# A change to a kernel

A Trainium2 kernel in raw Bass for eight cores. Each change is traced through the code before it is run; then its result is given, and at the end why.

## The inputs

From the reference program:

~~~python
kernel_name = 'mk_macaron_d1_jaxref_1024_5a7643'
def setup_inputs(seed: int = 0):
    np.random.seed(seed)
    _w = jnp.asarray
    def _L0_attn_setup():
        import jax, jax.numpy as jnp
        import numpy as np
        D_MODEL = 1024
        N_HEAD = 16
        HEAD_DIM = D_MODEL // N_HEAD
        LN_EPS = 1e-05
        def _split_heads(y, B, T):
            return y.reshape(B, T, N_HEAD, HEAD_DIM).transpose(1, 0, 2, 3)
        def _layernorm(y, gamma, beta):
            mu = jnp.mean(y, axis=-1, keepdims=True)
            var = jnp.mean(jnp.square(y - mu), axis=-1, keepdims=True)
            return (y - mu) * jax.lax.rsqrt(var + LN_EPS) * gamma + beta
        key = jax.random.key(seed)
        ks = jax.random.split(key, 8)
        B, T = (2, 2048)
        s = 1.0 / np.sqrt(D_MODEL)
        x = jax.random.normal(ks[0], (B, T, D_MODEL), dtype=jnp.float32)
        Wq = jax.random.uniform(ks[1], (D_MODEL, D_MODEL), jnp.float32, -s, s)
        Wk = jax.random.uniform(ks[2], (D_MODEL, D_MODEL), jnp.float32, -s, s)
        Wv = jax.random.uniform(ks[3], (D_MODEL, D_MODEL), jnp.float32, -s, s)
        Wg = jax.random.uniform(ks[4], (D_MODEL, D_MODEL), jnp.float32, -s, s)
        Wo = jax.random.uniform(ks[5], (D_MODEL, D_MODEL), jnp.float32, -s, s)
        gamma = jnp.ones((D_MODEL,), jnp.float32)
        beta = jnp.zeros((D_MODEL,), jnp.float32)
        return {'x': x, 'Wq': Wq, 'Wk': Wk, 'Wv': Wv, 'Wg': Wg, 'Wo': Wo, 'gamma': gamma, 'beta': beta}
    _L0_attn_in = _L0_attn_setup()
    def _L0_ffn_setup():
        import jax, jax.numpy as jnp
        import numpy as np
        DIM = 1024
        def _reference_tuple_inner(x, W_r, W_k, W_v, mu_r, mu_k):
            B, T, C = x.shape
            x_prev = jnp.concatenate([jnp.zeros((B, 1, C), x.dtype), x[:, :-1, :]], axis=1)
            xr = mu_r * x + (1.0 - mu_r) * x_prev
            xk = mu_k * x + (1.0 - mu_k) * x_prev
            r = jax.nn.sigmoid(jnp.einsum('btc,dc->btd', xr, W_r))
            k = jnp.einsum('btc,dc->btd', xk, W_k)
            k_act = jnp.square(jax.nn.relu(k))
            out = r * jnp.einsum('btc,dc->btd', k_act, W_v)
            new_state = x[:, -1, :]
            return (out, new_state)
        key = jax.random.key(seed)
        ks = jax.random.split(key, 6)
        B, T, C = (8, 2048, DIM)
        x = jax.random.normal(ks[0], (B, T, C), dtype=jnp.float32)
        s = 1.0 / np.sqrt(C)
        W_r = jax.random.uniform(ks[1], (C, C), jnp.float32, -s, s)
        W_k = jax.random.uniform(ks[2], (C, C), jnp.float32, -s, s)
        W_v = jax.random.uniform(ks[3], (C, C), jnp.float32, -s, s)
        mu_r = jax.random.uniform(ks[4], (C,), jnp.float32)
        mu_k = jax.random.uniform(ks[5], (C,), jnp.float32)
        return {'x': x, 'W_r': W_r, 'W_k': W_k, 'W_v': W_v, 'mu_r': mu_r, 'mu_k': mu_k}
    _L0_ffn_in = _L0_ffn_setup()
    _d = {
        "L0_attn_x": _L0_attn_in["x"],
        "L0_attn_Wq": _L0_attn_in["Wq"],
        "L0_attn_Wk": _L0_attn_in["Wk"],
        "L0_attn_Wv": _L0_attn_in["Wv"],
        "L0_attn_Wg": _L0_attn_in["Wg"],
        "L0_attn_Wo": _L0_attn_in["Wo"],
        "L0_attn_gamma": _L0_attn_in["gamma"],
        "L0_attn_beta": _L0_attn_in["beta"],
        "L0_ffn_W_r": _L0_ffn_in["W_r"],
        "L0_ffn_W_k": _L0_ffn_in["W_k"],
        "L0_ffn_W_v": _L0_ffn_in["W_v"],
        "L0_ffn_mu_r": _L0_ffn_in["mu_r"],
        "L0_ffn_mu_k": _L0_ffn_in["mu_k"],
    }
    _x0 = _d["L0_attn_x"]
    _d["L0_attn_x"] = jax.random.normal(jax.random.fold_in(jax.random.key(seed), 1), (32, 2048, 1024), dtype=_x0.dtype)
    del _x0
    return _d
~~~

## The kernel

This version passes the check below. Parts that the changes do not touch are left out, as marked.

~~~python
import numpy as np
import concourse.bass as bass
import concourse.mybir as mybir
from concourse.bass_utils import run_bass_kernel_spmd
F32 = mybir.dt.float32
BF16 = mybir.dt.bfloat16
AF = mybir.ActivationFunctionType
ALU = mybir.AluOpType
NCORES = 8
B_PER_CORE = 4
T = 2048
D = 1024
NJ = 8
NG = 16
TW = 512
CT = 128
UP = 130
W_NAMES = ["wr", "wkf", "wvf", "wq", "wk", "wv", "wg", "wo"]
NSTEP = 3 * NG
A0, F2 = NG, 2 * NG
NN = NG * NJ
def is_attn(i):
    return A0 <= i < F2
def lx(i):
    if i <= 17:
        return i
    return 2 * i - 17 if i <= 33 else i + 16
def ly(a):
    return 18 + 2 * a
def ffn_units():
    n, out = 0, {}
    for i in range(NSTEP):
        if not is_attn(i):
            for kind in ("K", "R", "O", "V") if i == F2 else ("K", "R", "V"):
                for m in range(NJ):
                    out[i, kind, m] = n
                    n += 1
    return out
def extras(N):
    a, j = N // NJ, N % NJ
    if j < 4:
        return [("V", NJ * a + 2 * j), ("V", NJ * a + 2 * j + 1)]
    if a >= 1:
        return [("O", NJ * (a - 1) + 2 * (j - 4)), ("O", NJ * (a - 1) + 2 * (j - 4) + 1)]
    return []
def attn_units():
    out = {("G", 0): 0}
    n = 1
    for N in range(NN):
        for key in [("Q", N), ("K", N)] + ([("G", N + 1)] if N + 1 < NN else []) + extras(N):
            out[key] = n
            n += 1
    return out
FU = ffn_units()
AU = attn_units()
FU1 = FU[A0 - 1, "V", NJ - 1] + 1
AU_LAST = [max(n for n in AU.values() if n % 3 == b) // 3 + 1 for b in range(3)]
def tile(j):
    return slice(TW * j, TW * j + TW)
def bt(ap):
    return ap.rearrange("p (b t) -> p b t", b=4)
def build_program():
    nc = bass.Bass("TRN2", target_bir_lowering=False)
    d_x = nc.dram_tensor("x", [NG, NJ, 128, TW], F32, kind="ExternalInput").ap()
    d_w = {n: nc.dram_tensor(n, [D, D], F32, kind="ExternalInput").ap() for n in W_NAMES}
    d_vecs = nc.dram_tensor("vecs", [128, 64], F32, kind="ExternalInput").ap()
    d_maskf = nc.dram_tensor("maskf", [128, 256], F32, kind="ExternalInput").ap()
    d_o = nc.dram_tensor("o", [NG, NJ, 128, TW], F32, kind="ExternalOutput").ap()
    d_x1 = nc.dram_tensor("x1", [NG, NJ, 128, TW], F32, kind="Internal").ap()
    d_x2 = nc.dram_tensor("x2", [NG, NJ, 128, TW], F32, kind="Internal").ap()
    d_ws = {n: nc.dram_tensor(n + "_s", [128, NJ * D], BF16, kind="Internal").ap()
            for n in ["wr", "wkf", "wvf", "wo"]}
    def at(name, width, dtype, offset, parts=128):
        return nc.alloc_sbuf_tensor_at("s_" + name, [parts, width], dtype, offset=offset)
    KB = 1024
    BASE = 16512
    FW = BASE
    AW = FW + 48 * KB
    SH = AW + 80 * KB
    W = [{}, {}]
    for n, name in enumerate(["wkf", "wr", "wvf"]):
        W[0][name] = at("W_" + name, NJ * D, BF16, FW + 16 * KB * n)
    for n, name in enumerate(["wv", "wg", "wq", "wk", "wo"]):
        W[0][name] = at("W_" + name, NJ * D, BF16, AW + 16 * KB * n)
    for n, name in enumerate(["wkf", "wr", "wvf"]):
        W[1][name] = at("W2_" + name, NJ * D, BF16, AW + 16 * KB * n)
    wo_raw = at("wo_raw", NJ * D, BF16, AW + 32 * KB)
    xres = at("xres", NJ * TW, F32, AW + 64 * KB)
    V = at("V", 4 * D, BF16, FW)
# ... lines 90 to 118 left out
    U = at("U", 4 * NJ * UP, BF16, o)
# ... lines 120 to 131 left out
    vecs = at("vecs", 64, F32, o + 512)
# ... lines 133 to 141 left out
    xk, kact, sg = [xk1, xk2], [kact1, kact2], [s1, s2]
    xn, yraw = [xn0, xn1], [yraw0, yraw1]
    Uv = U[:].rearrange("p (r t) -> p r t", t=UP)
    P = [nc.alloc_psum_tensor(f"P{b}", [128, 512], F32) for b in range(8)]
    PS0, PS1, PY, PH, PL = P[3], P[4], P[5], P[6], P[7]
    PSS = [PS0, PS1]
# ... lines 148 to 154 left out
    s_w = [{n: sem(f"w{p}_landed_{n}") for n in names}
           for p, names in enumerate([["wkf", "wr", "wvf", "wq", "wk", "wv", "wg", "wo"], ["wkf", "wr", "wvf"]])]
    s_wst = {n: sem("w_stored_" + n) for n in ["wkf", "wr", "wvf", "wo"]}
    s_wo_raw = sem("wo_raw_landed")
    s_wo_sc = sem("wo_scaled")
# ... lines 160 to 173 left out
    v_cen, v_app = sem("x_centred"), sem("x_normed")
    v_yc, v_yn = sem("y_centred"), sem("y_normed")
    t_k, t_r, t_v = sem("mm_ffn_k"), sem("mm_ffn_r"), sem("mm_ffn_v")
    v_carry, v_d, v_xk, v_xr = sem("carry_ready"), sem("d_ready"), sem("xk_ready"), sem("xr_ready")
    v_kact, v_x = sem("kact_ready"), sem("x_updated")
    t_q, t_kk, t_g, t_vt, t_o = sem("mm_q"), sem("mm_k"), sem("mm_g"), sem("mm_vt"), sem("mm_o")
# ... lines 180 to 186 left out
    s_kt = [sem(f"kT_landed_{s}") for s in range(3)]
    mur1 = lambda j: vecs[:, 32 + j:33 + j]
    muk1 = lambda j: vecs[:, 40 + j:41 + j]
    def phase(i):
        return 0 if i < A0 else 1
    def fidx(i):
        return i if i < A0 else i - NG
    def xsrc(i):
        return (d_x, d_x1, d_x2)[i // NG][i % NG]
    with nc.Block() as block:
        @block.sync
        def sync(e):
            e.dma_start(out=vecs[:, 0:32], in_=d_vecs[:, 0:32]).then_inc(s_vecs, 16)
            def load(i, h):
                e.dma_start(out=xres[:, 2048 * h:2048 * h + 2048].rearrange("p (j w) -> p j w", j=4),
                            in_=xsrc(i)[4 * h:4 * h + 4].rearrange("j p w -> p j w")).then_inc(s_xr[h], 16)
            def ffn(i):
                F = fidx(i)
                dst = (d_x1 if i < A0 else d_o)[i % NG]
                for h in range(2):
                    e.wait_ge(v_x, 4 * F + 2 * h + 2)
                    e.dma_start(out=dst[4 * h:4 * h + 4].rearrange("j p w -> p j w"),
                                in_=xres[:, 2048 * h:2048 * h + 2048].rearrange("p (j w) -> p j w", j=4)
                                ).then_inc(s_xo[h], 16)
                if i + 1 < NSTEP and not is_attn(i + 1):
                    for h in range(2):
                        e.wait_ge(s_xo[h], 16 * (F + 1))
                        load(i + 1, h)
            for h in range(2):
                load(0, h)
            for n in ["wkf", "wr", "wvf"]:
                e.wait_ge(s_w[0][n], 16)
                e.dma_start(out=d_ws[n], in_=W[0][n][:]).then_inc(s_wst[n], 16)
            for i in range(A0):
                ffn(i)
                if i == 4:
                    e.wait_ge(s_wo_sc, 8)
                    e.dma_start(out=d_ws["wo"], in_=wo_raw[:]).then_inc(s_wst["wo"], 16)
            for h in range(2):
                e.wait_ge(s_xo[h], 16 * NG)
            e.wait_ge(s_wst["wo"], 16)
            e.dma_start(out=W[0]["wo"][:], in_=d_ws["wo"]).then_inc(s_w[0]["wo"], 16)
            for N in range(NN):
                n = AU["K", N]
                e.wait_ge(evA[n % 3], n // 3 + 1)
                if N >= 3:
                    e.wait_ge(t_y, N - 2)
                e.dma_start(out=bt(kT[N % 3][:]), in_=k_[N % 3][:], transpose=True).then_inc(s_kt[N % 3], 16)
                if N == NN - 4:
                    e.wait_ge(t_vt, NN)
                    e.wait_ge(s_wst["wkf"], 16)
                    e.dma_start(out=W[1]["wkf"][:], in_=d_ws["wkf"]).then_inc(s_w[1]["wkf"], 16)
            e.wait_ge(t_g, NN)
            e.wait_ge(s_wst["wr"], 16)
            e.dma_start(out=W[1]["wr"][:], in_=d_ws["wr"]).then_inc(s_w[1]["wr"], 16)
            e.wait_ge(t_q, NN)
            e.wait_ge(s_wst["wvf"], 16)
            e.dma_start(out=W[1]["wvf"][:], in_=d_ws["wvf"]).then_inc(s_w[1]["wvf"], 16)
            e.wait_ge(t_o, NN)
            for s in range(4):
# ... lines 247 to 257 left out
        def gpsimd(e):
            def wload(name, dst, s):
                e.dma_start(out=dst.rearrange("p (i e) -> p i e", i=NJ),
                            in_=d_w[name].rearrange("(i p) e -> p i e", p=128)).then_inc(s, 16)
            def xbload(i):
                for h in range(2):
                    if i > 0:
                        e.wait_ge(v_app, 4 * (i - 1) + 2 * h + 2)
                    if i >= F2:
                        for s in range(4):
                            e.wait_ge(s_xao[s], 16 * 2 * (i - F2 + 1))
                    elif i >= A0:
                        e.wait_ge(s_xo[h], 16 * (i - A0 + 1))
                    e.dma_start(out=xb[:, 2048 * h:2048 * h + 2048].rearrange("p (j w) -> p j w", j=4),
                                in_=xsrc(i)[4 * h:4 * h + 4].rearrange("j p w -> p j w")).then_inc(s_xb[h], 16)
            def xaload(z):
                if z >= 4:
                    e.wait_ge(s_xao[z % 4], 16 * (z // 4))
                e.dma_start(out=xa[z % 4][:], in_=d_x1[z // NJ, z % NJ]).then_inc(s_xa[z % 4], 16)
            def xastore(z):
                if z // NJ == NG - 1:
                    n = FU[F2, "O", z % NJ]
                    e.wait_ge(evF[n % 6], n // 6 + 1)
                else:
                    n = AU["O", z]
                    e.wait_ge(evA[n % 3], n // 3 + 1)
                e.dma_start(out=d_x2[z // NJ, z % NJ], in_=xa[z % 4][:]).then_inc(s_xao[z % 4], 16)
            xbload(0)
            wload("wkf", W[0]["wkf"], s_w[0]["wkf"])
            e.dma_start(out=mask[:], in_=d_maskf[:, 0:128]).then_inc(s_mask, 16)
            e.dma_start(out=ident[:], in_=d_maskf[:, 128:256]).then_inc(s_ident, 16)
            wload("wr", W[0]["wr"], s_w[0]["wr"])
            wload("wvf", W[0]["wvf"], s_w[0]["wvf"])
            xbload(1)
            for i in range(A0):
                xbload(i + 2)
                if i == 0:
                    wload("wo", wo_raw, s_wo_raw)
                elif i <= 3:
                    name = ("wk", "wv", "wg")[i - 1]
                    wload(name, W[0][name], s_w[0][name])
                elif i == 6:
                    e.wait_ge(s_wst["wo"], 16)
                    wload("wq", W[0]["wq"], s_w[0]["wq"])
            e.wait_ge(t_v, NJ * NG)
            for n in ["wkf", "wr", "wvf"]:
                e.wait_ge(s_wst[n], 16)
            for z in range(4):
                xaload(z)
            for a in range(NG):
                if a >= 1:
                    for m in range(NJ):
                        z = NJ * (a - 1) + m
                        xastore(z)
                        if m >= 1:
                            xaload(z + 3)
                        if m == 5:
                            xbload(A0 + a + 2)
                    xaload(NJ * a + 3)
                else:
                    xbload(A0 + a + 2)
            for m in range(NJ):
                z = NJ * (NG - 1) + m
# ... lines 321 to 323 left out
            for i in range(F2, NSTEP - 2):
                xbload(i + 2)
        @block.tensor
        def tensor(e):
            def mm(*args, **kw):
                return e.matmul(*args, skip_group_check=True, **kw)
            def col(wt, k, m):
                return wt[:, D * k + 128 * m:D * k + 128 * m + 128]
            def stats(L, src, squares, s_src, src0, s_squares, squares0):
                if L > 0:
                    e.wait_ge(a_rs, L)
                for j in range(NJ):
                    e.wait_ge(s_squares, squares0 + j + 1)
                    if s_src is not None:
                        e.wait_ge(s_src[j // 4], src0)
                    mm(PL[0:1, :], onesneg[:], src[:, tile(j)], start=(j == 0), stop=(j == NJ - 1))
                    i = mm(PL[64:65, :], onespos[:], squares[:, tile(j)], start=(j == 0), stop=(j == NJ - 1),
                           tile_position=(0, 64))
                i.then_inc(t_stat, 1)
            def xstats(i):
                stats(lx(i), xb, xsq, s_xb, 16 * (i + 1), a_xsq, NJ * i)
            def ystats(a):
                stats(ly(a), yraw[a % 2], ysq, None, 0, v_ysq, NJ * a)
            def bcast_mean(L):
                e.wait_ge(a_ems, L + 1)
                e.wait_ge(v_var, L + 1)
                mm(PL[:, :], ones1b[:], ems[:, :], start=True, stop=True).then_inc(t_fb1, 1)
            def bcast_rstd(L):
                e.wait_ge(a_ep_row, L + 1)
                e.wait_ge(a_nm, L + 1)
                mm(PL[:, :], ones1b[:], eps_[:, :], start=True, stop=True).then_inc(t_fb2, 1)
            def fbank(i, kind, m):
                n = FU[i, kind, m]
                if n >= 6:
                    e.wait_ge(evF[n % 6], n // 6)
                if FU1 <= n < FU1 + 6:
                    if n % 6 < 3:
                        e.wait_ge(evA[n % 6], AU_LAST[n % 6])
                    elif n % 6 < 5:
                        e.wait_ge(v_st, 2 * NN)
                    else:
                        e.wait_ge(a_y, NN)
                return P[n % 6]
            def ffn_k(i, m):
                F, wt = fidx(i), W[phase(i)]["wkf"]
                if m == 0 and F % NG == 0:
                    e.wait_ge(s_w[phase(i)]["wkf"], 16)
                p = fbank(i, "K", m)
                for k in range(NJ):
                    if m == 0:
                        e.wait_ge(v_xk, NJ * F + k + 1)
                    n = mm(p[:, :], col(wt, k, m), xk[phase(i)][:, tile(k)], start=(k == 0), stop=(k == NJ - 1))
                n.then_inc(t_k, 1)
            def ffn_r(i, m):
                F, wt = fidx(i), W[phase(i)]["wr"]
                if m == 0 and F % NG == 0:
                    e.wait_ge(s_w[phase(i)]["wr"], 16)
                p = fbank(i, "R", m)
                for k in range(NJ):
                    if m == 0:
                        e.wait_ge(v_xr, NJ * F + k + 1)
                    n = mm(p[:, :], col(wt, k, m), xr[:, tile(k)], start=(k == 0), stop=(k == NJ - 1))
                n.then_inc(t_r, 1)
            def ffn_v(i, m):
                F, wt = fidx(i), W[phase(i)]["wvf"]
                if m == 0 and F % NG == 0:
                    e.wait_ge(s_w[phase(i)]["wvf"], 16)
                p = fbank(i, "V", m)
                for k in range(NJ):
                    if m == 0:
                        e.wait_ge(v_kact, NJ * F + k + 1)
                    n = mm(p[:, :], col(wt, k, m), kact[phase(i)][:, tile(k)], start=(k == 0), stop=(k == NJ - 1))
                n.then_inc(t_v, 1)
            def ffn(i):
                nxt = i + 1 < NSTEP
                for m in range(NJ):
                    ffn_k(i, m)
                    if nxt and m == 0:
                        xstats(i + 1)
                    elif nxt and m == 2:
                        bcast_mean(lx(i + 1))
                    elif nxt and m == 4:
                        bcast_rstd(lx(i + 1))
                for m in range(NJ):
                    ffn_r(i, m)
                if i == 2:
                    e.wait_ge(s_wo_raw, 16)
                    e.wait_ge(s_betab, 1)
                    e.wait_ge(a_rs, lx(i + 1) + 1)
                    for m in range(NJ):
                        for k in range(NJ):
                            n = mm(PL[:, 4 * m:4 * m + 1], col(wo_raw, k, m), betab[:, k:k + 1],
                                   start=(k == 0), stop=(k == NJ - 1))
                    n.then_inc(s_wob_mm, 1)
                for m in range(NJ):
                    ffn_v(i, m)
            def abank(kind, idx):
                n = AU[kind, idx]
                if n >= 3:
                    e.wait_ge(evA[n % 3], n // 3)
                else:
                    e.wait_ge(evF[n], FU1 // 6)
                return P[n % 3]
            def proj(kind, N, w, signal):
                a, j = N // NJ, N % NJ
                if j == 0:
                    e.wait_ge(v_app, 4 * (A0 + a) + 4)
                if N == 0:
                    e.wait_ge(s_w[0][w], 16)
                p = abank(kind, N)
                for k in range(NJ):
                    n = mm(p[:, :], col(W[0][w], k, j), xn[a % 2][:, tile(k)], start=(k == 0), stop=(k == NJ - 1))
                n.then_inc(signal, 1)
            def v_tile(z):
                a, n, b = z // NJ, (z % NJ) // 4, z % 4
                if z == 0:
                    e.wait_ge(s_w[0]["wv"], 16)
                p = abank("V", z)
                for k in range(NJ):
                    i = mm(p[:, :], xn[a % 2][:, TW * k + 128 * b:TW * k + 128 * b + 128],
                           W[0]["wv"][:, D * k + 512 * n:D * k + 512 * n + 512], start=(k == 0), stop=(k == NJ - 1))
                i.then_inc(t_vt, 1)
            def o_tile(z):
                a, m = z // NJ, z % NJ
                if z == 0:
                    e.wait_ge(s_w[0]["wo"], 16)
                if m == 0:
                    e.wait_ge(v_yn, 4 * a + 4)
                p = abank("O", z) if a < NG - 1 else fbank(F2, "O", m)
                for k in range(NJ):
                    n = mm(p[:, :], col(W[0]["wo"], k, m), yraw[a % 2][:, tile(k)], start=(k == 0), stop=(k == NJ - 1))
                n.then_inc(t_o, 1)
# ... lines 456 to 473 left out
            def outputs(N):
# ... lines 475 to 483 left out
                for b in range(4):
                    for hh in range(2):
                        v0 = D * b + 128 * j + 64 * hh
                        i = mm(PY[64 * hh:64 * hh + 64, 128 * b:128 * b + 128], V[:, v0:v0 + 64],
                               st[N % 2][hh][:, 128 * b:128 * b + 128], start=(b == 0), stop=False,
                               tile_position=(0, 64 * hh))
                i.then_inc(t_yi, 1)
                e.wait_ge(v_hp, N + 1)
                e.wait_ge(s_kt[N % 3], 16 * (N // 3 + 1))
                if a < NG - 1:
                    if N > 0:
                        e.wait_ge(v_h, N)
                    mm(PH[:, :], ident[:], hp[N % 3][:], start=True, stop=False)
                    for b in range(4):
                        i = mm(PH[:, 128 * b:128 * b + 128], kT[N % 3][:, 128 * b:128 * b + 128],
                               V[:, D * b + 128 * j:D * b + 128 * j + 128], start=False, stop=(b == 3))
                    i.then_inc(t_h, 1)
                e.wait_ge(t_yi, N + 1)
                for b in range(4):
                    i = mm(PY[:, 128 * b:128 * b + 128], hp[N % 3][:, 128 * b:128 * b + 128],
                           q[N % 3][:, 128 * b:128 * b + 128], start=False, stop=(b == 3))
                i.then_inc(t_y, 1)
            e.wait_ge(s_memset, 7)
            xstats(0)
            bcast_mean(0)
            bcast_rstd(0)
            for i in range(A0):
                ffn(i)
            for n in ["wkf", "wr", "wvf"]:
                e.wait_ge(s_wst[n], 16)
            proj("G", 0, "wg", t_g)
            e.wait_ge(s_ident, 16)
            for N in range(NN):
                a, j = N // NJ, N % NJ
                L = ly(a - 1) if j == 2 else lx(A0 + a + 1)
                ln = (j == 2 and a >= 1) or j == 4
                if ln and j == 2:
                    ystats(a - 1)
                elif ln:
                    xstats(A0 + a + 1)
                proj("Q", N, "wq", t_q)
                if N >= 1:
                    scores(N - 1)
                proj("K", N, "wk", t_kk)
                if ln:
                    bcast_mean(L)
                if N >= 2:
                    outputs(N - 2)
                if N + 1 < NN:
                    proj("G", N + 1, "wg", t_g)
                if ln:
                    bcast_rstd(L)
                for kind, z in extras(N):
                    if kind == "V":
# ... lines 538 to 541 left out
            scores(NN - 1)
            ffn_k(i, 0)
            outputs(NN - 2)
            ffn_k(i, 1)
            outputs(NN - 1)
            ffn_k(i, 2)
            ffn_k(i, 3)
            ystats(NG - 1)
            ffn_k(i, 4)
# ... lines 551 to 569 left out
        def scalar(e):
            def squares(i, j):
                if j % 4 == 0:
                    e.wait_ge(s_xb[j // 4], 16 * (i + 1))
                if j == 0 and i > 0:
                    e.wait_ge(t_stat, lx(i - 1) + 1)
                e.activation(xsq[:, tile(j)], xb[:, tile(j)], AF.Square).then_inc(a_xsq, 1)
            def ln_mean(L):
                e.wait_ge(t_stat, L + 1)
                e.copy(ems[:, :], PL[0:1, :]).then_inc(a_ems, 1)
                e.activation(msq[:, :], PL[0:1, :], AF.Square).then_inc(a_sq, 1)
            def ln_rstd(L):
                e.wait_ge(v_var, L + 1)
                e.activation(msq[:, :], msq[:, :], AF.Ln, bias=epsb[:]).then_inc(a_ln, 1)
                e.wait_ge(a_ln, L + 1)
                e.activation(eps_[:, :], msq[:, :], AF.Exp, scale=-0.5).then_inc(a_ep_row, 1)
            def ln_nm(L, s_before, before):
                if before:
                    e.wait_ge(s_before, before)
                e.wait_ge(t_fb1, L + 1)
                e.copy(nm[:], PL[:, :]).then_inc(a_nm, 1)
            def ln_rs(L):
                e.wait_ge(t_fb2, L + 1)
                e.copy(rs[:], PL[:, :]).then_inc(a_rs, 1)
            def relu(i, m):
                F, n = fidx(i), FU[i, "K", m]
                e.wait_ge(t_k, NJ * F + m + 1)
                if NJ * F + m >= 2:
                    e.wait_ge(v_kact, NJ * F + m - 1)
                e.activation(kr[m % 2][:], P[n % 6][:, :], AF.Relu).then_inc(evF[n % 6], 1)
            def sigmoid(i, m):
                F, n = fidx(i), FU[i, "R", m]
                e.wait_ge(t_r, NJ * F + m + 1)
                if m == 0 and F > 0:
                    e.wait_ge(v_x, 4 * F)
                e.activation(sg[phase(i)][:, tile(m)], P[n % 6][:, :], AF.Sigmoid).then_inc(evF[n % 6], 1)
            def ffn(i):
                nxt = i + 1 < NSTEP
                L = lx(i + 1) if nxt else None
                relu(i, 0)
                if nxt:
                    ln_mean(L)
                relu(i, 1)
                if nxt:
                    ln_rstd(L)
                relu(i, 2)
                if nxt:
                    ln_nm(L, v_app, 4 * (i + 1))
                relu(i, 3)
                relu(i, 4)
                if nxt:
                    ln_rs(L)
                for m in range(5, NJ):
                    relu(i, m)
                for m in range(NJ):
                    sigmoid(i, m)
                if i == 2:
                    e.wait_ge(s_wob_mm, 1)
                    e.copy(wob[:], PL[:, 0:32].rearrange("p (m c) -> p m c", c=4)[:, :, 0]).then_inc(s_wob, 1)
                if i + 2 < NSTEP:
                    for j in range(NJ):
                        squares(i + 2, j)
            def decays(N):
                e.wait_ge(v_M, N + 1)
# ... lines 634 to 647 left out
            def g_evac(N):
                n = AU["G", N]
                e.wait_ge(t_g, N + 1)
                if N > 0:
                    e.wait_ge(a_A, N)
                e.activation(la[:], P[n % 3][:, :], AF.Exp, scale=-1.0).then_inc(evA[n % 3], 1)
                e.wait_ge(evA[n % 3], n // 3 + 1)
                e.activation(la[:], la[:], AF.Ln, bias=oneb[:]).then_inc(a_la, 1)
            def v_evac(z):
                a, half, b = z // NJ, (z % NJ) // 4, z % 4
                n = AU["V", z]
                e.wait_ge(t_vt, z + 1)
                if b == 0 and a > 0:
                    e.wait_ge(t_y, NJ * (a - 1) + 4 * half + 4)
                e.copy(V[:, D * b + 512 * half:D * b + 512 * half + 512], P[n % 3][:, :]).then_inc(evA[n % 3], 1)
            def y_evac(N):
                a, j = N // NJ, N % NJ
                e.wait_ge(t_y, N + 1)
                if a >= 2 and j == 0:
                    e.wait_ge(t_o, NJ * (a - 1))
                e.copy(yraw[a % 2][:, tile(j)], PY[:, :]).then_inc(a_y, 1)
            e.wait_ge(s_vecs, 16)
            e.copy(betab[:], vecs[:, 24:32]).then_inc(s_betab, 1)
            e.wait_ge(s_memset, 7)
            for j in range(NJ):
                squares(0, j)
            ln_mean(0)
            ln_rstd(0)
            ln_nm(0, None, 0)
            ln_rs(0)
            for j in range(NJ):
                squares(1, j)
            for i in range(A0):
                ffn(i)
            g_evac(0)
            for N in range(NN):
                a, j = N // NJ, N % NJ
                L = ly(a - 1) if j == 2 else lx(A0 + a + 1)
                ln = (j == 2 and a >= 1) or j == 4
                decays(N)
                if N >= 1 and extras(N - 1) and extras(N - 1)[1][0] == "V":
                    v_evac(extras(N - 1)[1][1])
                if ln:
                    ln_mean(L)
                if ln:
                    ln_rstd(L)
                if N >= 2:
                    y_evac(N - 2)
                if ln and j == 2:
                    ln_nm(L, v_app, 4 * (A0 + a) + 4)
                elif ln:
                    ln_nm(L, v_yn, 4 * a)
                if N + 1 < NN:
                    g_evac(N + 1)
                if ln:
                    ln_rs(L)
                if extras(N) and extras(N)[0][0] == "V":
                    v_evac(extras(N)[0][1])
                if j < 4 and a >= 1:
                    squares(A0 + a + 1, 2 * j)
                    squares(A0 + a + 1, 2 * j + 1)
            i = F2
            L = ly(NG - 1)
            relu(i, 0)
            y_evac(NN - 2)
            relu(i, 1)
            y_evac(NN - 1)
            relu(i, 2)
            relu(i, 3)
            ln_mean(L)
            relu(i, 4)
            ln_rstd(L)
            relu(i, 5)
            ln_nm(L, v_app, 4 * (i + 1))
# ... lines 722 to 727 left out
            L = lx(i + 1)
# ... lines 729 to 737 left out
        def vector(e):
            def var(L):
                e.wait_ge(a_sq, L + 1)
                e.tensor_tensor(msq[:, :], PL[64:65, :], msq[:, :], ALU.subtract).then_inc(v_var, 1)
            def two(buf, p):
                return buf[:, 1024 * p:1024 * p + 1024].rearrange("p (r w) -> p r w", r=2)
            def row(buf):
                return buf[:].unsqueeze(1).to_broadcast([128, 2, TW])
            def x_centre(i, p):
                if p == 0:
                    e.wait_ge(a_nm, lx(i) + 1)
                e.tensor_tensor(two(xb, p), two(xb, p), row(nm), ALU.add).then_inc(v_cen, 1)
            def u_carry(i):
                e.tensor_copy(Uv[:, :, 1], Uv[:, :, UP - 1]).then_inc(v_carry, 1)
            def u_norm(i, p):
                if p == 0:
                    e.wait_ge(a_rs, lx(i) + 1)
                    if fidx(i) > 0:
                        e.wait_ge(v_carry, fidx(i))
                e.wait_ge(v_cen, 4 * i + p + 1)
                e.tensor_tensor(Uv[:, 8 * p:8 * p + 8, 2:UP].rearrange("p (j b) t -> p j b t", b=4),
                                two(xb, p).rearrange("p j (b t) -> p j b t", b=4),
                                row(rs).rearrange("p j (b t) -> p j b t", b=4), ALU.mult).then_inc(v_app, 1)
            def u_diff(i, p):
                e.wait_ge(v_app, 4 * i + p + 1)
                e.tensor_tensor(dd[:, 1024 * p:1024 * p + 1024].rearrange("p (r t) -> p r t", t=CT),
                                Uv[:, 8 * p:8 * p + 8, 2:UP], Uv[:, 8 * p:8 * p + 8, 1:UP - 1],
                                ALU.subtract).then_inc(v_d, 1)
            def mix_k(i, j):
                e.wait_ge(v_d, 4 * fidx(i) + j // 2 + 1)
                e.scalar_tensor_tensor(bt(xk[phase(i)][:, tile(j)]), bt(dd[:, tile(j)]), muk1(j),
                                       Uv[:, 4 * j:4 * j + 4, 2:UP], ALU.mult, ALU.add).then_inc(v_xk, 1)
            def mix_r(i, j):
                e.scalar_tensor_tensor(bt(xr[:, tile(j)]), bt(dd[:, tile(j)]), mur1(j),
                                       Uv[:, 4 * j:4 * j + 4, 2:UP], ALU.mult, ALU.add).then_inc(v_xr, 1)
            def square_k(i, m):
                n = FU[i, "K", m]
                e.wait_ge(evF[n % 6], n // 6 + 1)
                e.tensor_tensor(kact[phase(i)][:, tile(m)], kr[m % 2][:], kr[m % 2][:], ALU.mult).then_inc(v_kact, 1)
            def gate(i, m):
                F, n = fidx(i), FU[i, "V", m]
                e.wait_ge(t_v, NJ * F + m + 1)
                if m == 0:
                    r = FU[i, "R", NJ - 1]
                    e.wait_ge(evF[r % 6], r // 6 + 1)
                if m % 2 == 0 and 4 * F + m // 2 > 0:
                    e.wait_ge(v_x, 4 * F + m // 2)
                e.scalar_tensor_tensor(tr[:, tile(m % 2)], P[n % 6][:, :], 0.5, sg[phase(i)][:, tile(m)],
                                       ALU.mult, ALU.mult).then_inc(evF[n % 6], 1)
            def residual(i, p):
                F = fidx(i)
                if p % 2 == 0:
                    e.wait_ge(s_xr[p // 2], 16 * (F + 1))
                for m in (2 * p, 2 * p + 1):
                    n = FU[i, "V", m]
                    e.wait_ge(evF[n % 6], n // 6 + 1)
                e.tensor_tensor(xres[:, 1024 * p:1024 * p + 1024], xres[:, 1024 * p:1024 * p + 1024], tr[:],
                                ALU.add).then_inc(v_x, 1)
            def x_norm(i, p):
                if p == 0:
                    e.wait_ge(a_rs, lx(i) + 1)
                e.wait_ge(v_cen, 4 * i + p + 1)
                e.tensor_tensor(two(xn[i % 2], p), two(xb, p), row(rs), ALU.mult).then_inc(v_app, 1)
            def ffn_tail(i):
                ffn_next = i + 1 < NSTEP and not is_attn(i + 1)
                if ffn_next:
                    for p in range(4):
                        u_norm(i + 1, p)
                    for p in range(4):
                        u_diff(i + 1, p)
                    for j in range(NJ):
                        mix_k(i + 1, j)
                elif i + 1 < NSTEP:
                    for p in range(4):
                        x_norm(i + 1, p)
                for p in range(4):
                    gate(i, 2 * p)
                    gate(i, 2 * p + 1)
                    residual(i, p)
            def ffn(i):
                nxt = i + 1 < NSTEP
                ffn_next = nxt and not is_attn(i + 1)
                for j in range(3):
                    mix_r(i, j)
                square_k(i, 0)
                mix_r(i, 3)
                mix_r(i, 4)
                if nxt:
                    var(lx(i + 1))
                square_k(i, 1)
                mix_r(i, 5)
                square_k(i, 2)
                mix_r(i, 6)
                mix_r(i, 7)
                if ffn_next:
                    u_carry(i + 1)
                square_k(i, 3)
                if nxt:
                    x_centre(i + 1, 0)
                square_k(i, 4)
                if nxt:
                    x_centre(i + 1, 1)
                    x_centre(i + 1, 2)
                square_k(i, 5)
                if nxt:
                    x_centre(i + 1, 3)
                square_k(i, 6)
                square_k(i, 7)
                if i == 2:
                    e.wait_ge(s_wob_mm, 1)
                    for k in range(NJ):
                        e.tensor_single_scalar(wo_raw[:, D * k:D * k + D], wo_raw[:, D * k:D * k + D],
                                               vecs[:, 16 + k:17 + k], ALU.mult).then_inc(s_wo_sc, 1)
                ffn_tail(i)
            def scan(N):
                e.wait_ge(a_la, N + 1)
                if N > 0:
                    e.wait_ge(a_A, N)
                e.tensor_tensor_scan(lam[:], resetm[:], la[:], 0.0, ALU.mult, ALU.add).then_inc(v_lam, 1)
                e.wait_ge(v_lam, N + 1)
                e.tensor_tensor(bt(la[:]), bt(lam[:]), bt(lam[:])[:, :, 63:64].to_broadcast([128, 4, CT]),
                                ALU.subtract).then_inc(v_M, 1)
            def scale_q(N):
                n = AU["Q", N]
                e.wait_ge(t_q, N + 1)
                if N >= 3:
                    e.wait_ge(t_y, N - 2)
                e.wait_ge(a_epos, N + 1)
                e.tensor_tensor(q[N % 3][:], P[n % 3][:, :], ep[:], ALU.mult).then_inc(evA[n % 3], 1)
            def scale_k(N):
                n = AU["K", N]
                e.wait_ge(t_kk, N + 1)
                e.wait_ge(a_eneg, N + 1)
                e.tensor_tensor(k_[N % 3][:], P[n % 3][:, :], em[:], ALU.mult).then_inc(evA[n % 3], 1)
            def scale_h(N):
                j = N % NJ
                e.wait_ge(a_A, N + 1)
                if N >= NJ:
                    e.wait_ge(v_h, N - NJ + 1)
                else:
                    e.wait_ge(v_zero, 3)
                if N >= 3:
                    e.wait_ge(t_y, N - 2)
                e.tensor_tensor(bt(hp[N % 3][:]), bt(hst[:, tile(j)]),
                                A1[:, 4 * (N % 2):4 * (N % 2) + 4].unsqueeze(2).to_broadcast([128, 4, CT]),
                                ALU.mult).then_inc(v_hp, 1)
            def mask_s(N):
                for hh in range(2):
                    if hh == 0:
                        e.wait_ge(t_s, N + 1)
                        if N >= 2:
                            e.wait_ge(t_y, N - 1)
                    e.tensor_tensor(bt(st[N % 2][hh][:]), bt(PSS[hh][:, :]),
                                    mask[:].unsqueeze(1).to_broadcast([128, 4, CT]), ALU.mult).then_inc(v_st, 1)
            def update_h(N):
                j = N % NJ
                if N // NJ < NG - 1:
                    e.wait_ge(t_h, N + 1)
                    e.tensor_tensor(hst[:, tile(j)].rearrange("p (r c) -> p r c", c=64),
                                    PH[:, :].rearrange("p (r c) -> p r c", c=64),
                                    A2[:, 8 * (N % 3):8 * (N % 3) + 8].unsqueeze(2).to_broadcast([128, 8, 64]),
                                    ALU.mult).then_inc(v_h, 1)
            def square_y(N):
                a, j = N // NJ, N % NJ
                e.wait_ge(a_y, N + 1)
                if j == 0 and a > 0:
                    e.wait_ge(t_stat, ly(a - 1) + 1)
                e.tensor_tensor(ysq[:, tile(j)], yraw[a % 2][:, tile(j)], yraw[a % 2][:, tile(j)],
                                ALU.mult).then_inc(v_ysq, 1)
            def y_centre(a, p):
                if p == 0:
                    e.wait_ge(a_nm, ly(a) + 1)
                e.tensor_tensor(two(yraw[a % 2], p), two(yraw[a % 2], p), row(nm), ALU.add).then_inc(v_yc, 1)
            def y_norm(a, p):
                if p == 0:
                    e.wait_ge(a_rs, ly(a) + 1)
                e.wait_ge(v_yc, 4 * a + p + 1)
                e.tensor_tensor(two(yraw[a % 2], p), two(yraw[a % 2], p), row(rs), ALU.mult).then_inc(v_yn, 1)
            def o_add(z):
                m = z % NJ
                n = AU["O", z] if z // NJ < NG - 1 else FU[F2, "O", m]
                p, ev = (P[n % 3], evA[n % 3]) if z // NJ < NG - 1 else (P[n % 6], evF[n % 6])
                e.wait_ge(t_o, z + 1)
                e.wait_ge(s_xa[z % 4], 16 * (z // 4 + 1))
                e.scalar_tensor_tensor(xa[z % 4][:], p[:, :], wob[:, m:m + 1], xa[z % 4][:],
                                       ALU.add, ALU.add).then_inc(ev, 1)
            e.memset(onesneg[:], -1.0 / 1024).then_inc(s_memset, 1)
            e.memset(onespos[:], 1.0 / 1024).then_inc(s_memset, 1)
            e.memset(ones1b[:], 1.0).then_inc(s_memset, 1)
            e.memset(epsb[:], 1e-5).then_inc(s_memset, 1)
            e.memset(oneb[:], 1.0).then_inc(s_memset, 1)
            e.memset(A2[:], 0.0).then_inc(s_memset, 1)
            e.memset(Uv[:, :, 0:2], 0.0).then_inc(s_memset, 1)
            e.memset(resetm[:], 1.0).then_inc(s_memset, 1)
            e.wait_ge(s_memset, 8)
            e.memset(bt(resetm[:])[:, :, 0:1], 0.0).then_inc(s_memset, 1)
            e.wait_ge(s_vecs, 16)
            e.tensor_scalar(vecs[:, 32:48], vecs[:, 0:16], 1.0, -1.0, ALU.mult, ALU.add).then_inc(s_mum1, 1)
            e.wait_ge(s_mum1, 1)
            var(0)
            for p in range(4):
                x_centre(0, p)
            for p in range(4):
                u_norm(0, p)
            for p in range(4):
                u_diff(0, p)
            for j in range(NJ):
                mix_k(0, j)
            for i in range(A0):
                ffn(i)
            for n in ["wkf", "wr", "wvf"]:
                e.wait_ge(s_wst[n], 16)
            for hh in range(2):
                e.wait_ge(evF[3 + hh], FU1 // 6)
                e.memset(PSS[hh][:, :], 0.0).then_inc(v_zero, 1)
            e.memset(hst[:], 0.0).then_inc(v_zero, 1)
            e.wait_ge(s_memset, 9)
            scan(0)
            e.wait_ge(s_mask, 16)
            e.wait_ge(s_wob, 1)
            for N in range(NN):
                a, j = N // NJ, N % NJ
                if N >= 1 and extras(N - 1) and extras(N - 1)[1][0] == "O":
                    o_add(extras(N - 1)[1][1])
                if j == 3 and a >= 1:
                    for p in range(4):
                        y_norm(a - 1, p)
                if N >= 1:
                    mask_s(N - 1)
                if j == 2 and a >= 1:
                    var(ly(a - 1))
                elif j == 4:
                    var(lx(A0 + a + 1))
                scale_q(N)
                scale_h(N)
                if j == 6:
                    for p in range(4):
                        if a < NG - 1:
                            x_norm(A0 + a + 1, p)
                        else:
                            u_norm(F2, p)
# ... lines 979 to 1035 left out
def make_maskf():
    tri = np.triu(np.ones((CT, CT), dtype=np.float32))
    return np.ascontiguousarray(np.concatenate([tri, np.eye(CT, dtype=np.float32)], axis=1))
def host_pre(xc):
    v = xc.reshape(B_PER_CORE, NG, CT, NJ, 128)
    v = v.transpose(1, 3, 4, 0, 2)
    return np.ascontiguousarray(v.reshape(NG, NJ, 128, TW))
def host_post(oc):
    v = oc.reshape(NG, NJ, 128, B_PER_CORE, CT)
    v = v.transpose(3, 0, 4, 1, 2)
    return np.ascontiguousarray(v.reshape(B_PER_CORE, T, D))
# ... lines 1047 to 1056 left out
    vecs = np.zeros((128, 64), dtype=np.float32)
# ... lines 1058 to 1062 left out
def kernel(**inputs):
    x, wT, vecs = prep_inputs(**inputs)
    nc = build_program()
    maskf = make_maskf()
    in_maps = [{"x": host_pre(x[B_PER_CORE * c:B_PER_CORE * (c + 1)]), "vecs": vecs, "maskf": maskf, **wT}
               for c in range(NCORES)]
    res = run_bass_kernel_spmd(nc, in_maps, core_ids=list(range(NCORES)))
    return np.concatenate([host_post(np.asarray(r["o"], np.float32))
                           for r in res.results], axis=0)
~~~

## The check

Each version is built for the chip and then run in the instruction-level simulator with its race detector on. The run must end, and the outputs must be finite and agree with the reference within bounds. A version can fail by a data race, a semaphore race, a deadlock, NaN or inf, wrong values, a read of memory that it has not written, or a refusal by the build. The simulator fills memory that was never written with NaN and refuses most reads of bytes that still belong to an earlier tile.

## Change 1, to the kernel above

~~~diff
--- before.py
+++ after.py
@@ -212,14 +212,15 @@
                     for h in range(2):
                         e.wait_ge(s_xo[h], 16 * (F + 1))
                         load(i + 1, h)
+            e.wait_ge(s_w[0]["wvf"], 16)
             for h in range(2):
                 load(0, h)
-            for n in ["wkf", "wr", "wvf"]:
-                e.wait_ge(s_w[0][n], 16)
-                e.dma_start(out=d_ws[n], in_=W[0][n][:]).then_inc(s_wst[n], 16)
             for i in range(A0):
                 ffn(i)
-                if i == 4:
+                if 3 <= i <= 5:
+                    n = ("wkf", "wr", "wvf")[i - 3]
+                    e.dma_start(out=d_ws[n], in_=W[0][n][:]).then_inc(s_wst[n], 16)
+                if i == 10:
                     e.wait_ge(s_wo_sc, 8)
                     e.dma_start(out=d_ws["wo"], in_=wo_raw[:]).then_inc(s_wst["wo"], 16)
             for h in range(2):
@@ -284,19 +285,19 @@
                 e.dma_start(out=d_x2[z // NJ, z % NJ], in_=xa[z % 4][:]).then_inc(s_xao[z % 4], 16)
             xbload(0)
             wload("wkf", W[0]["wkf"], s_w[0]["wkf"])
+            xbload(1)
+            wload("wr", W[0]["wr"], s_w[0]["wr"])
+            wload("wvf", W[0]["wvf"], s_w[0]["wvf"])
             e.dma_start(out=mask[:], in_=d_maskf[:, 0:128]).then_inc(s_mask, 16)
             e.dma_start(out=ident[:], in_=d_maskf[:, 128:256]).then_inc(s_ident, 16)
-            wload("wr", W[0]["wr"], s_w[0]["wr"])
-            wload("wvf", W[0]["wvf"], s_w[0]["wvf"])
-            xbload(1)
             for i in range(A0):
                 xbload(i + 2)
                 if i == 0:
                     wload("wo", wo_raw, s_wo_raw)
-                elif i <= 3:
-                    name = ("wk", "wv", "wg")[i - 1]
+                elif 6 <= i <= 8:
+                    name = ("wk", "wv", "wg")[i - 6]
                     wload(name, W[0][name], s_w[0][name])
-                elif i == 6:
+                elif i == 12:
                     e.wait_ge(s_wst["wo"], 16)
                     wload("wq", W[0]["wq"], s_w[0]["wq"])
             e.wait_ge(t_v, NJ * NG)
@@ -394,6 +395,26 @@
                         e.wait_ge(v_kact, NJ * F + k + 1)
                     n = mm(p[:, :], col(wt, k, m), kact[phase(i)][:, tile(k)], start=(k == 0), stop=(k == NJ - 1))
                 n.then_inc(t_v, 1)
+            def ffn_first():
+                e.wait_ge(s_w[0]["wkf"], 16)
+                for k in range(NJ):
+                    e.wait_ge(v_xk, k + 1)
+                    for m in range(6):
+                        n = mm(P[m][:, :], col(W[0]["wkf"], k, m), xk[0][:, tile(k)],
+                               start=(k == 0), stop=(k == NJ - 1))
+                        if k == NJ - 1:
+                            n.then_inc(t_k, 1)
+                xstats(1)
+                ffn_k(0, 6)
+                ffn_k(0, 7)
+                for m in range(NJ):
+                    ffn_r(0, m)
+                    if m == 1:
+                        bcast_mean(lx(1))
+                    elif m == 3:
+                        bcast_rstd(lx(1))
+                for m in range(NJ):
+                    ffn_v(0, m)
             def ffn(i):
                 nxt = i + 1 < NSTEP
                 for m in range(NJ):
@@ -507,7 +528,8 @@
             xstats(0)
             bcast_mean(0)
             bcast_rstd(0)
-            for i in range(A0):
+            ffn_first()
+            for i in range(1, A0):
                 ffn(i)
             for n in ["wkf", "wr", "wvf"]:
                 e.wait_ge(s_wst[n], 16)
@@ -603,6 +625,23 @@
                 if m == 0 and F > 0:
                     e.wait_ge(v_x, 4 * F)
                 e.activation(sg[phase(i)][:, tile(m)], P[n % 6][:, :], AF.Sigmoid).then_inc(evF[n % 6], 1)
+            def ffn_first():
+                for m in range(6):
+                    relu(0, m)
+                ln_mean(lx(1))
+                relu(0, 6)
+                relu(0, 7)
+                ln_rstd(lx(1))
+                sigmoid(0, 0)
+                sigmoid(0, 1)
+                ln_nm(lx(1), v_app, 4)
+                sigmoid(0, 2)
+                sigmoid(0, 3)
+                ln_rs(lx(1))
+                for m in range(4, NJ):
+                    sigmoid(0, m)
+                for j in range(NJ):
+                    squares(2, j)
             def ffn(i):
                 nxt = i + 1 < NSTEP
                 L = lx(i + 1) if nxt else None
@@ -677,7 +716,8 @@
             ln_rs(0)
             for j in range(NJ):
                 squares(1, j)
-            for i in range(A0):
+            ffn_first()
+            for i in range(1, A0):
                 ffn(i)
             g_evac(0)
             for N in range(NN):
@@ -814,6 +854,22 @@
                     gate(i, 2 * p)
                     gate(i, 2 * p + 1)
                     residual(i, p)
+            def ffn_first():
+                for j in range(4):
+                    mix_r(0, j)
+                square_k(0, 0)
+                square_k(0, 1)
+                var(lx(1))
+                for m in range(2, 6):
+                    square_k(0, m)
+                for j in range(4, NJ):
+                    mix_r(0, j)
+                square_k(0, 6)
+                square_k(0, 7)
+                u_carry(1)
+                for p in range(4):
+                    x_centre(1, p)
+                ffn_tail(0)
             def ffn(i):
                 nxt = i + 1 < NSTEP
                 ffn_next = nxt and not is_attn(i + 1)
@@ -843,11 +899,11 @@
                     x_centre(i + 1, 3)
                 square_k(i, 6)
                 square_k(i, 7)
-                if i == 2:
+                if 3 <= i < 3 + NJ:
+                    k = i - 3
                     e.wait_ge(s_wob_mm, 1)
-                    for k in range(NJ):
-                        e.tensor_single_scalar(wo_raw[:, D * k:D * k + D], wo_raw[:, D * k:D * k + D],
-                                               vecs[:, 16 + k:17 + k], ALU.mult).then_inc(s_wo_sc, 1)
+                    e.tensor_single_scalar(wo_raw[:, D * k:D * k + D], wo_raw[:, D * k:D * k + D],
+                                           vecs[:, 16 + k:17 + k], ALU.mult).then_inc(s_wo_sc, 1)
                 ffn_tail(i)
             def scan(N):
                 e.wait_ge(a_la, N + 1)
@@ -939,11 +995,11 @@
                 x_centre(0, p)
             for p in range(4):
                 u_norm(0, p)
-            for p in range(4):
                 u_diff(0, p)
-            for j in range(NJ):
-                mix_k(0, j)
-            for i in range(A0):
+                mix_k(0, 2 * p)
+                mix_k(0, 2 * p + 1)
+            ffn_first()
+            for i in range(1, A0):
                 ffn(i)
             for n in ["wkf", "wr", "wvf"]:
                 e.wait_ge(s_wst[n], 16)
~~~

### Trace

1. The diff, in order.
- sync, start: a wait on `s_w[0]["wvf"]` now precedes `load(0, h)` into `xres`. The three early stores `W[0][n]` → `d_ws[n]`, with their `s_w[0][n]` waits, are removed.
- sync, loop: those stores come after `ffn(3..5)`, and the `wo` store moves from i = 4 to i = 10.
- gpsimd: `xbload(1)` moves ahead of the `wr`/`wvf` loads, and mask/ident come after them. `wk`, `wv`, `wg` load at i = 6..8, and `wq` at i = 12.
- tensor: `ffn_first` interleaves six K tiles over P[0..5], then stats on PL, then R and V.
- scalar: `ffn_first` does six relus, then `ln_mean(lx(1))`, and so on.
- vector: `ffn_first`; the `wo_raw` scaling is spread over i = 3..10; the prologue interleaves `u_diff` and `mix_k` per p.

2. sync stores. The removed waits were on `s_w[0]` for wkf, wr and wvf; only wvf's remains. Is the wkf store at i = 3 ordered behind its load? `ffn(3)` waits `v_x` ≥ 14 and then 16. `v_x` comes from `residual`, behind `gate`, behind `t_v`, and tensor issued those matmuls after waiting `s_w[0]["wkf"]`, `"wr"` and `"wvf"` ≥ 16. The chain carries the order. Each `s_wst[n]` still receives one increment of 16, so its waiters see the same final value.

3. `wo` path. Vector scales slice k = i − 3 for i = 3..10, eight increments of `s_wo_sc`, each before `ffn_tail(i)`. sync waits for 8 after `ffn(10)`, which already needs `v_x` ≥ 44, later than the slice at i = 10. `s_wob_mm` is posted by tensor at i = 2, so the scaling at i = 3 does not overwrite `wo_raw` under those matmuls. `wq` shares AW + 32 KB with `wo_raw`; its load at i = 12 waits `s_wst["wo"]` ≥ 16, posted by the store after i = 10. No cycle shows there.

4. gpsimd start. `xbload(1)` waits `v_app` ≥ 2 and then ≥ 4 before `wr` and `wvf` are issued. Could `v_app` need `wr` or `wvf`? `u_norm(0, p)` needs `a_rs` ≥ 1 and `v_cen`, which come from `xstats(0)`, `bcast_mean(0)`, `bcast_rstd(0)` and `ln_*(0)`. Those need `s_xb` at 16, `s_memset` and `s_vecs`, none of them behind the weights. sync's wait on wvf comes after the `vecs` load was issued, so `s_vecs` is reached. Closed.

5. Vector prologue. For each p: `u_norm(0,p)`, `u_diff(0,p)` (waits `v_app` ≥ p + 1), `mix_k(0,2p)` and `mix_k(0,2p+1)` (wait `v_d` ≥ p + 1). For p = 0 this is `v_app` 1, `v_d` 1, `v_xk` 2; for p = 3 it is 4, 4, 8. Column 1 of `Uv` comes from the memset covered by `e.wait_ge(s_memset, 8)`. `mix_r` follows `mix_k(0,7)`, which waited `v_d` ≥ 4. In order.

6. Tensor `ffn_first`. For k = 0 it waits `v_xk` ≥ 1 and writes P[0]..P[5] with start; for k = 7 it stops and posts `t_k` six times, reaching 6 in m order. Six open groups sit in six different banks, so one group's first matmul does not clear another's bits: the Trainium skill's PSUM page limits that clear to the 2 KiB bank of the output. `FU[0,"K",m]` = m, so relu(0,m) reads P[m], matching. `xstats(1)` waits `a_rs` ≥ 1 and `a_xsq` up to 16, from `squares(1, j)`, which scalar issues before `ffn_first`. So `t_stat` reaches 2 without any relu. Then `ffn_k(0, 6)` has n = 6 and waits `evF[0]` ≥ 1, that is, relu(0,0).

7. Scalar against vector in `ffn_first`. relu has `if NJ * F + m >= 2: e.wait_ge(v_kact, NJ * F + m - 1)`, because `kr` has two slots. With F = 0:
- m = 0, 1: no `v_kact` wait.
- m = 2: `v_kact` ≥ 1.
- m = 3: ≥ 2.
- m = 4: ≥ 3.
- m = 5: ≥ 4.
Only after m = 5 does scalar reach `ln_mean(lx(1))`, whose second activation posts `a_sq`.

8. Vector's order is mix_r(0..3), `square_k(0, 0)`, `square_k(0, 1)`, `var(lx(1))`, then `square_k` 2 to 5. After the two squares `v_kact` = 2. `var(1)` begins `e.wait_ge(a_sq, L + 1)`; `lx(1)` = 1, so it needs `a_sq` ≥ 2. The first `a_sq` increment came from `ln_mean(0)`; the second comes from `ln_mean(lx(1))`.

9. Question: can anything break the tie? Scalar passes relu 0, 1, 2 (`v_kact` 1) and 3 (`v_kact` 2). relu(0,4) needs `v_kact` = 3, which `square_k(0, 2)` posts, and that stands behind `var(1)` in vector's stream. `var(1)` needs `a_sq` = 2, which stands behind relu(0,4) and relu(0,5) in scalar's stream. In the printed code `v_kact` is posted only by `square_k`, and `a_sq` only by `ln_mean`. Each engine has its own instruction stream, in which a wait holds what follows. The old `ffn` placed `ln_mean` right after relu(0) and `var` before `square_k(i, 1)`, so it had no such cycle. The two engines stop for ever.

10. What else stops? Tensor passes `ffn_k(0, 6)` and `ffn_k(0, 7)` (`evF[0]`, `evF[1]` ≥ 1), then `ffn_r(0, 0)` with n = 8 waits `evF[2]` ≥ 1, satisfied by relu(0,2). `ffn_r(0, 1)`, n = 9, uses `evF[3]`, satisfied by relu(0,3). Then `bcast_mean(1)` waits `a_ems` ≥ 2 and stops too. No tensor work posts `v_kact` or `a_sq`, so it gives no way out. The rest of scalar's `ffn_first` is never reached.

11. The left-out lines do not lie inside either `ffn_first` stream. Before the stop, steps 2 to 6 show no unordered access. The cycle is independent of timing: it is met in the first FFN step on every schedule. The forecast is a deadlock between scalar's relu(0,4) and vector's `var(lx(1))`.

Verdict before the run: it deadlocks (chance of passing: 2 in 100).

### Result

The version deadlocked.

~~~text
DeadlockException: Deadlock detected!
simulate(): machine quiescent with 5 timeline(s) still parked — deadlock:
  Core 0: ACT waits for DVE, DVE waits for ACT.
  Core 0: ACT is stuck at I-23080 (EventSemaphore, just before kernel.py:621): kact_ready (Sem170) is 2 and must be >= 3. DVE I-28048 (TensorTensor, kernel.py:816) would add 1, but comes 3 instructions after I-28045, where DVE is stuck; 253 more instructions would add to it.
  Core 0: DVE is stuck at I-28045 (EventSemaphore, just before kernel.py:781): mean_sq_row (Sem152) is 1 and must be >= 2. ACT I-23087 (Activation, kernel.py:602) would add 1, but comes 7 instructions after I-23080, where ACT is stuck; 62 more instructions would add to it.
  Core 0: PE is stuck at I-1876 (EventSemaphore, just before kernel.py:330): xr_ready (Sem169) is 4 and must be >= 5. DVE I-28055 (TensorScalarPtr, kernel.py:811) would add 1, but comes 10 instructions after I-28045, where DVE is stuck; 251 more instructions would add to it.
  Core 0: SP is stuck at I-126 (EventSemaphore, just before kernel.py:208): x_updated (Sem171) is 0 and must be >= 2. DVE I-28111 (TensorTensor, kernel.py:834) would add 1, but comes 66 instructions after I-28045, where DVE is stuck; 127 more instructions would add to it.
  Core 0: PL is stuck at I-855 (EventSemaphore, just before kernel.py:272): x_normed (Sem160) is 4 and must be >= 6. DVE I-28072 (TensorTensor, kernel.py:798) would add 1, but comes 27 instructions after I-28045, where DVE is stuck; 187 more instructions would add to it.
~~~

## Trying a fix

Step 9 found it. ACT is stuck with `kact_ready` 2 of 3, at relu(0,4); DVE with `mean_sq_row` 1 of 2, in `var(lx(1))`. That `var` has to follow at least `square_k(0, 3)`; after the loop over 2 to 5 suffices and keeps the interleaved K tiles.

~~~diff
--- before.py
+++ after.py
@@ -860,7 +860,7 @@
                 square_k(0, 0)
                 square_k(0, 1)
-                var(lx(1))
                 for m in range(2, 6):
                     square_k(0, m)
+                var(lx(1))
                 for j in range(4, NJ):
                     mix_r(0, j)
~~~

relu(0,5) needs `v_kact` 4, now posted before `var(lx(1))`; `ln_mean(lx(1))` then brings `a_sq` to 2. After `var`, `mix_r` raises `v_xr` to 8 for `ffn_r(0, 0)`, and `bcast_mean(lx(1))` still waits for `v_var` 2 before rewriting PL. No count or buffer changes. The remaining risk is a fault in the moved weight stores or loads that the deadlock hid; their printed waits order them through `v_x`, `s_wo_sc` and `s_wst`. Chance of passing: 90 in 100.

The patched version passed the check.

The pass confirms that the circular wait is gone and that the rest of the change holds in the simulator; the patched version was not run on a chip. The patch cures the fault. It gives up only the early place of `var(lx(1))`: by the waits it could stand after `square_k(0, 3)`, a placing that no run tested. The cycle could also be opened on the other engine: by the printed waits, `ln_mean(lx(1))` placed before relu(0,4) in scalar's `ffn_first` needs only `t_stat` 2, which tensor posts without `v_kact` 3 or `a_sq` 2. No run tested that either.

## Why change 1 failed

The rule comes from the code's waits together with the Trainium skill's statement that each engine has its own instruction stream: a wait holds what follows it, so no wait may depend on an increment queued behind a wait that depends on it in turn. In the first kernel `ln_mean(L)` followed `relu(i, 0)` directly, which protected these lines.

A chip would be harmed too: the skill's hang page lists unsatisfiable semaphore waits as a cause of hangs. Not run there.

The trace in hindsight. The forecast was right, and by the true cause. Steps 7 to 9 decided it, and their counts hold.

Step 10 is false where it says "Then `bcast_mean(1)` waits `a_ems` ≥ 2 and stops too". Tensor never gets that far. `ffn_r(0, 0)` has `if m == 0:` and then `e.wait_ge(v_xr, NJ * F + k + 1)`; only mix_r(0..3) have run, so it stops at k = 4, needing 5. The message says `xr_ready` is 4 and must be >= 5. The finding is unaffected.

The pass of the patched version is consistent with steps 2 to 6 finding no other fault. The deciding steps did not rest on left-out lines.

To carry over. When a change reorders work on engines that wait for each other, run their streams side by side with the semaphore counts, including the waits for a free buffer slot. Check that the waits close no circle, in which each one needs an increment queued behind the next.
